# A change to a kernel

A Trainium2 kernel in Tile for eight cores. Each change is traced through the code before it is run; then its result is given, and at the end why.

## The inputs

From the reference program:

~~~python
kernel_name = 'mk_adaln_ffn_d2_seqx_r8_b6a31a'
~~~

The reference program's inputs, by name, type and shape, before any split over the cores:

~~~text
x: bfloat16 [8, 128, 128]
cond_1024: bfloat16 [8, 128]
L0_cond_Wx: bfloat16 [128, 128]
L0_cond_Wh: bfloat16 [128, 128]
L0_cond_b: bfloat16 [128]
L0_ffn_Wg: bfloat16 [16, 128]
L0_ffn_W1: bfloat16 [16, 128, 128]
L0_ffn_b1: bfloat16 [16, 128]
L0_ffn_W2: bfloat16 [16, 128, 128]
L0_ffn_b2: bfloat16 [16, 128]
L0_ffn_W3: bfloat16 [16, 128, 128]
L0_ffn_b3: bfloat16 [16, 128]
L1_cond_weight: bfloat16 [128, 128]
L1_ffn_W1: bfloat16 [512, 128]
L1_ffn_b1: bfloat16 [512]
L1_ffn_W2: bfloat16 [128, 512]
L1_ffn_b2: bfloat16 [128]
~~~

## The kernel

This version passes the check below.

~~~python
import concourse.bass as bass
import concourse.tile as tile
from concourse import mybir
from concourse.masks import make_identity
BF = mybir.dt.bfloat16
F16 = mybir.dt.float16
F32 = mybir.dt.float32
I16 = mybir.dt.int16
I32 = mybir.dt.int32
ACTF = mybir.ActivationFunctionType
ALU = mybir.AluOpType
AX = mybir.AxisListType
ET = mybir.EngineType
T = 128
D = 128
E = 16
H = 512
NCH = 4
CW = T // NCH
NA = 5
NB = 16
NP = 20
NI = 4
KL = NP + NI
TOL_LAST = 1.5 * 2.0 ** -10
TOL_MOE = 2.0 ** -8
def input_shard_spec():
    allc = ("core_a", "core_b", "hbm")
    return {"x": (allc, None, None), "cond_1024": (allc, None)}
def kernel(tc, ins, outs):
    nc = tc.nc
    sb = tc.tile_pool(name="sb", bufs=1)
    ps = tc.tile_pool(name="ps", bufs=1, space=bass.MemoryType.PSUM)
    with sb as sb, ps as ps:
        with tc.manual_schedule(engines={ET.PE, ET.Activation, ET.DVE, ET.SP, ET.Pool}):
            Kernel(tc, nc, ins, outs[0], sb, ps).run()
class Kernel:
    def __init__(self, tc, nc, ins, out, sb, ps):
        self.tc, self.nc, self.ins, self.out, self.sb, self.ps = tc, nc, ins, out, sb, ps
        self.bg = []
        self.bg2 = []
        self.npe = 0
        self.flip = 0
        self.credit = dict(PE=0.0, ACT=0.0, DVE=0.0)
    def bank(self, i, shape, dt, name):
        return self.ps.tile(shape, dt, tag=f"b{i ^ self.flip}", name=name)
    def t(self, shape, dt, name):
        return self.sb.tile(shape, dt, name=name, tag=name.rstrip("_"))
    def add(self, eng, cost, fn):
        self.bg.append((eng, cost, fn))
    def gap(self, n):
        self.bg.extend([("GAP", 0, None)] * n)
    def slot(self, pe=0.0, act=0.0, dve=0.0):
        c = self.credit
        for e, v in (("PE", pe), ("ACT", act), ("DVE", dve)):
            c[e] = min(c[e] + v, 250.0 if e != "PE" else 110.0)
        for bg in (self.bg, self.bg2):
            while bg:
                eng, cost, fn = bg[0]
                if eng == "GAP":
                    bg.pop(0)
                    break
                if eng == "ADD":
                    self.bg2.extend(fn)
                    bg.pop(0)
                    continue
                if c[eng] <= 0:
                    break
                c[eng] -= cost
                bg.pop(0)
                self.npe += eng == "PE"
                fn()
    def fill(self, q, n=128):
        b = self.B[0][:, 12:15, :] if q < 0 else self.A2[q]
        if b is None:
            return
        if q >= 0:
            b = b[:, 8:8 + n // CW, :]
        self.nc.tensor.matmul(b, lhsT=self.onesb[:], rhs=self.zer[:, 0:n].rearrange("p (a b) -> p a b", b=CW), start=False, stop=True, skip_group_check=True)
    def flush(self):
        for bg in (self.bg, self.bg2):
            while bg:
                eng, cost, fn = bg.pop(0)
                if eng == "ADD":
                    self.bg2.extend(fn)
                elif fn is not None:
                    fn()
    def run(self):
        nc = self.nc
        self.loads()
        self.recur()
        self.flip = 4
        self.moe(True)
        self.gather(True)
        with self.tc.If(self.okv < 2 * D):
            self.redo()
            self.gather(False)
    def loads(self):
        nc, ins, t = self.nc, self.ins, self.t
        sync, act, gp = nc.sync, nc.scalar, nc.gpsimd
        self.xn = t([T, D], BF, "xn")
        sync.dma_start(out=self.xn[:], in_=ins["x"][0])
        self.brow = t([128, D], BF, "brow")
        nc.vector.memset(self.brow[:], 0.0)
        self.wx = t([D, D], BF, "wx")
        act.dma_start(out=self.wx[:], in_=ins["L0_cond_Wx"][:, :])
        sync.dma_start(out=self.brow[0:1, :], in_=ins["L0_cond_b"].rearrange("(o d) -> o d", o=1))
        self.wh = t([D, D], BF, "wh")
        act.dma_start(out=self.wh[:], in_=ins["L0_cond_Wh"][:, :])
        act.preload_act_table_set("silu_and_others")
        self.ident = t([128, 128], BF, "ident")
        make_identity(nc, self.ident[:])
        self.condc = t([D, 1], BF, "condc")
        gp.dma_start(out=self.condc[:], in_=ins["cond_1024"].rearrange("o d -> d o"))
        self.zer = t([128, 128], BF, "zer")
        nc.vector.memset(self.zer[:], 0.0)
        self.hb = [t([D, T + 1], F16, f"hb{i}") for i in range(2)]
        self.dl = [t([D, T + 1], F16, f"dl{i}") for i in range(4)]
        for a in self.hb + self.dl:
            nc.vector.memset(a[:, 0:1], 0.0)
        self.onesb = t([128, 128], BF, "onesb")
        nc.vector.memset(self.onesb[:], 1.0)
        self.g12 = t([T, 12], F32, "g12")
        gp.memset(self.g12[:], 1e30)
        self.m20 = t([T, 20], F32, "m20")
        gp.memset(self.m20[:], 1e30)
        self.gg = t([T, H + 2], F32, "gg")
        gp.memset(self.gg[:, H:H + 2], 1e-5)
        self.hlp = t([T, 128], BF, "hlp")
        gp.memset(self.hlp[:], 0.0)
        self.cw = t([D, D], BF, "cw")
        sync.dma_start(out=self.cw[:], in_=ins["L1_cond_weight"][:, :])
        self.v2n = t([D, H], BF, "v2n")
        sync.dma_start(out=self.v2n[:], in_=ins["L1_ffn_W2"][:, :])
        self.v1T = t([128, H], BF, "v1T")
        sync.dma_start_transpose(out=self.v1T[:], in_=ins["L1_ffn_W1"][:, :])
        self.w1T = t([128, E, 128], BF, "w1T")
        self.w3T = t([128, E, 128], BF, "w3T")
        self.w2T = t([128, E, 128], BF, "w2T")
        self.wgT = t([D, E], BF, "wgT")
        self.b1n = t([128, 128], BF, "b1n")
        self.b3n = t([128, 128], BF, "b3n")
        for dst, nm in ((self.w1T, "L0_ffn_W1"), (self.w3T, "L0_ffn_W3"), (self.b1n, "L0_ffn_b1"), (self.b3n, "L0_ffn_b3"), (self.w2T, "L0_ffn_W2")):
            if nm[-2] == "b":
                gp.memset(dst[:], 0.0)
                sync.dma_start(out=dst[0:E, :], in_=ins[nm][:, :])
            else:
                sync.dma_start_transpose(out=dst[:].rearrange("p e b -> p (e b)"), in_=ins[nm].rearrange("e a b -> (e a) b"))
        sync.dma_start_transpose(out=self.wgT[:], in_=ins["L0_ffn_Wg"][:, :])
        self.b2n = t([128, 128], BF, "b2n")
        gp.memset(self.b2n[:], 0.0)
        self.wgb = t([T, 128], BF, "wgb")
        gp.memset(self.wgb[:], 0.0)
        sync.dma_start(out=self.b2n[0:E, :], in_=ins["L0_ffn_b2"][:, :])
        self.c1b = t([128, H], BF, "c1b")
        sync.dma_start(out=self.c1b[:], in_=ins["L1_ffn_b1"].rearrange("(o h) -> o h", o=1).broadcast_to([128, H]))
        self.c2b = t([128, D], BF, "c2b")
        gp.dma_start(out=self.c2b[:], in_=ins["L1_ffn_b2"].rearrange("(o h) -> o h", o=1).broadcast_to([128, D]))
    def recur(self):
        nc, t, bank = self.nc, self.t, self.bank
        wx, wh = self.wx, self.wh
        self.xT = xT = t([D, T], BF, "xT")
        whn = t([D, D], BF, "whn")
        NS = NA - 1
        nb = NB - NA
        n2 = NP - NB + 2
        B = self.B = [bank(4 + q, [D, 16, CW], F32, f"jb{q}") for q in range(NCH)]
        for q in range(NCH):
            nc.tensor.matmul(B[q][:], lhsT=self.zer[:], rhs=self.zer[:, 0:CW].unsqueeze(1).broadcast_to([128, 16, CW]), start=True, stop=True)
        xTp = bank(0, [D, T], BF, "xTp")
        nc.tensor.transpose(out=xTp[:], in_=self.xn[:], identity=self.ident[:])
        nc.vector.tensor_copy(out=xT[:], in_=xTp[:])
        xw = B[3][:, 12:16, :].rearrange("p a b -> p (a b)")
        A = [bank(q, [D, NS, CW], F32, f"ja{q}") for q in range(NCH)]
        nc.tensor.matmul(xw, lhsT=wx[:], rhs=xT[:], start=False, stop=True, skip_group_check=True)
        nc.tensor.matmul(xw, lhsT=self.brow[:], rhs=self.onesb[:], start=False, stop=True, skip_group_check=True)
        def fill_a(q):
            rhs = xT[:, q * CW:(q + 1) * CW].unsqueeze(1).broadcast_to([D, NS, CW])
            nc.tensor.matmul(A[q][:], lhsT=wx[:], rhs=rhs, start=True, stop=True)
            nc.tensor.matmul(A[q][:], lhsT=self.brow[:], rhs=self.onesb[:, 0:NS * CW], start=False, stop=True, skip_group_check=True)
            if q == 0:
                nc.tensor.matmul(A[0][:, :, 0], lhsT=wh[:], rhs=self.condc[:].broadcast_to([D, NS]), start=False, stop=True, skip_group_check=True)
        fill_a(0)
        fill_a(1)
        for q in range(NCH):
            nc.scalar.activation(out=self.hb[1][:, q * CW + 1:(q + 1) * CW + 1], in_=xw[:, q * CW:(q + 1) * CW], func=ACTF.Tanh)
        for q in range(NCH):
            nc.vector.tensor_copy(out=B[q][:, 0:nb, :], in_=xw[:, q * CW:(q + 1) * CW].unsqueeze(1).broadcast_to([D, nb, CW]))
        nc.vector.tensor_scalar(out=whn[:], in0=wh[:], scalar1=-1.0, scalar2=None, op0=ALU.mult)
        hb, dl = self.hb, self.dl
        self.A2 = A2 = [None] * NCH
        n2c = n2 * CW
        def refill(q, i):
            if i == 0:
                A2[q] = bank(q, [D, 16, CW], F32, f"jc{q}")
            n = n2 // 2
            o = A2[q][:, i // 2 * n:i // 2 * n + n, :]
            if i % 2 == 0:
                nc.tensor.matmul(o, lhsT=wx[:], rhs=xT[:, q * CW:(q + 1) * CW].unsqueeze(1).broadcast_to([D, n, CW]), start=(i == 0), stop=True, skip_group_check=True)
            else:
                nc.tensor.matmul(o, lhsT=self.brow[:], rhs=self.onesb[:, 0:CW].unsqueeze(1).broadcast_to([128, n, CW]), start=False, stop=True, skip_group_check=True)
                if q == 0:
                    nc.tensor.matmul(o[:, :, 0], lhsT=wh[:], rhs=self.condc[:].broadcast_to([D, n]), start=False, stop=True, skip_group_check=True)
        self.prep(lambda q: [("PE", 90, lambda i=i: refill(q, i)) for i in range(4)])
        self.H0 = H0 = hb[NP % 2]
        self.hm = H0[:, 1:T + 1]
        for k in range(2, NP + 1):
            if k == NB + 1:
                assert all(A2)
                self.experts(True)
            src, dst = hb[(k - 1) % 2], hb[k % 2]
            for q in range(NCH):
                pt, s = (A[q], k - 2) if k <= NA else (B[q], k - 1 - NA) if k <= NB else (A2[q], k - 1 - NB)
                if k == NA + 1 and q == 0:
                    nc.tensor.matmul(B[0][:, 0:nb, 0], lhsT=wh[:], rhs=self.condc[:].broadcast_to([D, nb]), start=False, stop=True, skip_group_check=True)
                if k == 2 and q > 1:
                    fill_a(q)
                nc.tensor.matmul(pt[:, s, :], lhsT=wh[:], rhs=src[:, q * CW:(q + 1) * CW], start=False, stop=True, skip_group_check=True)
                nc.scalar.activation(out=dst[:, q * CW + 1:(q + 1) * CW + 1], in_=pt[:, s, :], func=ACTF.Tanh)
                if k > NA:
                    n = self.npe
                    self.slot(pe=90, act=35, dve=119)
                    if self.npe == n and k <= NB:
                        self.fill(3, 96)
                elif k > 3:
                    self.fill(-1, 96)
        t32 = [[t([D, CW], F32, f"t32_{i}{q}") for q in range(NCH)] for i in range(2)]
        self.bg2.extend([("GAP", 0, None)] * 2)
        self.experts(False)
        for k in range(NP + 1, KL + 1):
            j = k - NP - 1
            for q in range(NCH):
                z = A2[q][:, n2 - 2 + j % 2, :]
                if j < 2:
                    nc.tensor.matmul(z, lhsT=wh[:], rhs=H0[:, q * CW:(q + 1) * CW], start=False, stop=True, skip_group_check=True)
                elif j > 2:
                    nc.tensor.matmul(z, lhsT=whn[:], rhs=dl[(k - 3) % 4][:, q * CW:(q + 1) * CW], start=False, stop=True, skip_group_check=True)
                if j > 0:
                    nc.tensor.matmul(z, lhsT=wh[:], rhs=dl[(k - 1) % 4][:, q * CW:(q + 1) * CW], start=False, stop=True, skip_group_check=True)
                tt = t32[k % 2][q]
                nc.scalar.activation(out=tt[:], in_=z, func=ACTF.Tanh)
                nc.vector.tensor_tensor(out=dl[k % 4][:, q * CW + 1:(q + 1) * CW + 1], in0=tt[:], in1=H0[:, q * CW + 1:(q + 1) * CW + 1], op=ALU.subtract)
                self.slot(pe=75, act=85, dve=70)
            if j < 3:
                self.silu(0, j, 1)
                if j > 0:
                    self.mul(0, j - 1)
        self.dK, self.dP = dl[KL % 4], dl[(KL - 1) % 4]
    def check(self):
        gp, t = self.nc.gpsimd, self.t
        dK = self.dK[:, 1:T + 1]
        c1 = t([D, T], F32, "c1")
        c2 = t([D, T], F32, "c2")
        self.ok = t([D, 2, T], BF, "ok")
        gp.tensor_tensor(out=c1[:], in0=dK, in1=self.dP[:, 1:T + 1], op=ALU.subtract)
        gp.tensor_tensor(out=c1[:], in0=c1[:], in1=c1[:], op=ALU.mult)
        gp.tensor_tensor(out=c2[:], in0=dK, in1=dK, op=ALU.mult)
        for i, (c, tol) in enumerate(((c1, TOL_LAST), (c2, TOL_MOE))):
            gp.tensor_scalar(out=self.ok[:, i, :], in0=c[:], scalar1=tol * tol, scalar2=None, op0=ALU.is_le)
    def redo(self):
        nc, t, bank = self.nc, self.t, self.bank
        H0, dK = self.H0, self.dK
        f32 = t([D, T], F32, "f32")
        def base():
            z = bank(0, [D, T], F32, "zf")
            nc.tensor.matmul(z[:], lhsT=self.brow[:], rhs=self.onesb[:], start=True, stop=False)
            nc.tensor.matmul(z[:], lhsT=self.wx[:], rhs=self.xT[:], start=False, stop=False)
            nc.tensor.matmul(z[:], lhsT=self.wh[:], rhs=H0[:, 0:T], start=False, stop=True)
            nc.tensor.matmul(z[:, 0:1], lhsT=self.wh[:], rhs=self.condc[:], start=False, stop=True, skip_group_check=True)
            return z
        with self.tc.For_i(0, T):
            z = base()
            nc.scalar.activation(out=H0[:, 1:T + 1], in_=z[:], func=ACTF.Tanh)
        nc.vector.memset(dK[:], 0.0)
        with self.tc.For_i(0, T):
            z = base()
            nc.tensor.matmul(z[:], lhsT=self.wh[:], rhs=dK[:, 0:T], start=False, stop=True, skip_group_check=True)
            nc.scalar.activation(out=f32[:], in_=z[:], func=ACTF.Tanh)
            nc.vector.tensor_tensor(out=dK[:, 1:T + 1], in0=f32[:], in1=H0[:, 1:T + 1], op=ALU.subtract)
        self.moe(False)
    def prep(self, refill):
        nc, t, bank = self.nc, self.t, self.bank
        v, gp = nc.vector, nc.gpsimd
        scale = 1.0 / (128.0 ** 0.5)
        ys = t([D, 1], F32, "ys")
        pr = t([D, D], F32, "pr")
        prs = t([D, D], BF, "prs")
        self.cwm = t([D, D], BF, "cwm")
        gp.tensor_scalar(out=ys[:], in0=self.condc[:], scalar1=scale, scalar2=None, op0=ALU.mult)
        gp.tensor_scalar(out=pr[:], in0=self.cw[:], scalar1=ys[:], scalar2=None, op0=ALU.mult)
        gp.tensor_tensor(out=prs[:], in0=pr[:], in1=pr[:], op=ALU.mult)
        dc = t([D, 1], F32, "dc")
        dp = t([D, 1], F32, "dp")
        mh = t([D, 1], F32, "mh")
        gp.memset(mh[:], -0.5)
        dgh = t([D, D], BF, "dgh")
        dgl = t([D, D], BF, "dgl")
        self.v2T = t([128, 4, D], BF, "v2T")
        w = [self.v2T[:].rearrange("p r d -> p (r d)"), self.v1T[:]]
        asum = t([128, 2], F32, "asum")
        hl = t([128, 4], BF, "hl")
        tmp = t([128, 2], F32, "tmp")
        self.ws = t([128, 2], F32, "ws")
        rw = self.rw = t([128, 2], F32, "rw")
        wi = t([128, 2, H], I16, "wi")
        p = {}
        def dmm():
            p["f"] = f = self.A2[0][:, 8:16, :].rearrange("p a b -> p (a b)")
            p["d"], p["m"], p["b"] = f[:, 0:1], f[:, 4:8], f[:, 128:256]
            nc.tensor.matmul(p["d"], lhsT=prs[:], rhs=self.onesb[:, 0:1], start=False, stop=True, skip_group_check=True)
        def dpow():
            v.tensor_scalar(out=dc[:], in0=p["d"], scalar1=1e-8, scalar2=None, op0=ALU.add)
            gp.tensor_tensor(out=dp[:], in0=dc[:], in1=mh[:], op=ALU.pow)
        def dbc(i):
            nc.tensor.matmul(p["b"], lhsT=self.onesb[:], rhs=(dgh, dgl)[i][:], start=False, stop=True, skip_group_check=True)
        def mm():
            nc.tensor.matmul(p["m"], lhsT=self.onesb[:], rhs=hl[:], start=False, stop=True, skip_group_check=True)
        def quant(i, h):
            self.add("DVE", 200, lambda: v.tensor_scalar(out=wi[:, i, h:h + 256], in0=w[i][:, h:h + 256], scalar1=rw[:, i:i + 1], scalar2=None, op0=ALU.mult))
            self.add("DVE", 135, lambda: v.tensor_scalar(out=w[i][:, h:h + 256], in0=wi[:, i, h:h + 256], scalar1=1.0, scalar2=-1.0, op0=ALU.min, op1=ALU.max))
        def tr(r):
            if r == 0:
                p["v"] = bank(1, [128, 4, D], BF, "v2p")
            nc.tensor.transpose(out=p["v"][:, r, :], in_=self.v2n[:, r * 128:(r + 1) * 128], identity=self.ident[:])
        self.bg.extend(refill(0))
        self.add("PE", 30, dmm)
        for r in range(4):
            self.add("PE", 107, lambda r=r: tr(r))
        self.add("ADD", 0, refill(3) + refill(2))
        self.add("DVE", 330, lambda: v.tensor_copy(out=self.v2T[:], in_=p["v"][:]))
        self.add("DVE", 70, dpow)
        self.add("ADD", 0, refill(1))
        for i in range(2):
            self.add("DVE", 600, lambda i=i: v.tensor_reduce(out=asum[:, i:i + 1], in_=w[i], axis=AX.X, op=ALU.add, apply_absolute_value=True))
        self.add("DVE", 70, lambda: v.tensor_copy(out=hl[:, 0:2], in_=asum[:]))
        self.add("DVE", 70, lambda: v.tensor_tensor(out=hl[:, 2:4], in0=asum[:], in1=hl[:, 0:2], op=ALU.subtract))
        self.add("DVE", 200, lambda: v.tensor_scalar(out=dgh[:], in0=self.ident[:], scalar1=dp[:], scalar2=None, op0=ALU.mult))
        self.add("DVE", 260, lambda: v.scalar_tensor_tensor(out=dgl[:], in0=self.ident[:], scalar=dp[:], in1=dgh[:], op0=ALU.mult, op1=ALU.subtract))
        self.gap(7)
        self.add("PE", 30, mm)
        self.gap(4)
        for i in range(2):
            self.add("PE", 107, lambda i=i: dbc(i))
        self.add("DVE", 70, lambda: v.tensor_reduce(out=tmp[:], in_=p["m"].rearrange("p (a b) -> p b a", b=2), axis=AX.X, op=ALU.add))
        self.add("DVE", 70, lambda: v.tensor_scalar(out=self.ws[:], in0=tmp[:], scalar1=1.0 / 65536.0, scalar2=1e-5, op0=ALU.mult, op1=ALU.max))
        self.add("DVE", 70, lambda: v.reciprocal(out=rw[:], in_=self.ws[:]))
        self.add("DVE", 260, lambda: v.tensor_tensor(out=self.cwm[:], in0=p["b"], in1=pr[:], op=ALU.mult))
        self.rw127 = t([128, 1], F32, "rw127")
        self.add("DVE", 70, lambda: v.tensor_scalar(out=self.rw127[:], in0=rw[:, 1:2], scalar1=127.0, scalar2=None, op0=ALU.mult))
        for i in range(2):
            quant(i, 0)
            quant(i, 256)
    def up(self, g, bk, whole=True):
        nc = self.nc
        u = [None, None]
        self.u[g] = u
        pres, mms = [], []
        for i, (bn, w) in enumerate(((self.b1n, self.w1T), (self.b3n, self.w3T))):
            n = 4 if whole else 1
            for j in range(0, 4, n):
                def pre(i=i, j=j, bn=bn):
                    if j == 0:
                        u[i] = self.bank(bk[i], [128, 4, T], F32, f"u{i}_{g}")
                    nc.tensor.matmul(u[i][:, j:j + n, :], lhsT=bn[:], rhs=self.ident[:, 4 * g + j:4 * g + j + n].unsqueeze(2).broadcast_to([128, n, T]), start=(j == 0), stop=True, skip_group_check=True)
                pres.append(pre)
            for j in range(4):
                def mm(i=i, j=j, w=w):
                    nc.tensor.matmul(u[i][:, j, :], lhsT=w[:, 4 * g + j, :], rhs=self.hm, start=False, stop=True, skip_group_check=True)
                mms.append(mm)
        return pres, mms
    def experts(self, first):
        if first:
            self.u = [None] * 4
            self.mm01 = []
            for g in range(2):
                pres, mms = self.up(g, (4 + 2 * g, 5 + 2 * g), False)
                self.mm01 += mms
                for f in pres:
                    self.bg2.append(("PE", 90, f))
        else:
            self.a1 = [self.t([128, 4, T], BF, f"a1_{g}") for g in range(4)]
            self.a2 = [self.t([128, 4, T], BF, f"a2_{g}") for g in range(4)]
            m = self.mm01
            for i in range(16):
                self.bg2.append(("PE", (110, 20, 20, 40)[i] if i < 4 else 75, m[i]))
    def silu(self, g, j=0, n=4):
        self.nc.scalar.activation(out=self.a1[g][:, j:j + n, :], in_=self.u[g][0][:, j:j + n, :], func=ACTF.Silu)
    def mul(self, g, j, n=1):
        self.nc.vector.tensor_tensor(out=self.a2[g][:, j:j + n, :], in0=self.u[g][1][:, j:j + n, :], in1=self.a1[g][:, j:j + n, :], op=ALU.mult)
    def moe(self, first):
        nc, t, bank = self.nc, self.t, self.bank
        v, a = nc.vector, nc.scalar
        g12, m20 = self.g12, self.m20
        if first:
            self.flush()
        else:
            for g in range(2):
                for fs in self.up(g, (2 * g, 2 * g + 1)):
                    for f in fs:
                        f()
        p2, m2 = self.up(2, (4, 5))
        p3, m3 = self.up(3, (7, 6))
        for f in p2[:1]:
            f()
        scp = bank(6, [T, E], F32, "scp")
        nc.tensor.matmul(scp[:], lhsT=self.H0[:, 1:T + 1], rhs=self.wgT[:], start=True, stop=False)
        for f in m2[:2]:
            f()
        nc.tensor.matmul(scp[:], lhsT=self.dK[:, 1:T + 1], rhs=self.wgT[:], start=False, stop=True)
        for f in m2[2:4] + p2[1:] + m2[4:] + p3[:1] + m3[:4]:
            f()
        a2, silu, mul = self.a2, self.silu, self.mul
        y = [None] * E
        ident = self.ident
        def down(g, *bks):
            e = -1
            for i, (bk, n) in enumerate(bks):
                yb = bank(bk, [T, n, D], F32, f"y_{g}{i}")
                for j in range(n):
                    e += 1
                    y[4 * g + e] = (yb, j)
                    nc.tensor.matmul(yb[:, j, :], lhsT=a2[g][:, e, :], rhs=self.w2T[:, 4 * g + e, :], start=(j == 0), stop=True, skip_group_check=True)
        if first:
            silu(0, 3, 1)
        else:
            silu(0)
            mul(0, 0, 2)
        u11 = t([128, 4, T], BF, "u11")
        a.copy(out=u11[:], in_=self.u[1][1][:])
        silu(1)
        v.tensor_reduce(out=g12[:, 0:4], in_=scp[:].rearrange("p (g k) -> p g k", k=4), axis=AX.X, op=ALU.max)
        xg = t([T, E], F32, "xg")
        v.tensor_scalar(out=xg[:], in0=scp[:], scalar1=1e-20, scalar2=None, op0=ALU.add)
        sg = t([T, E], F32, "sg")
        a.activation(out=sg[:], in_=xg[:], func=ACTF.Silu)
        nc.gpsimd.tensor_tensor(out=a2[1][:], in0=u11[:], in1=self.a1[1][:], op=ALU.mult)
        g8 = t([T, 8], F32, "g8")
        v.max(out=g8[:], in_=g12[:, 0:10])
        rx = t([T, E], F32, "rx")
        v.reciprocal(out=rx[:], in_=xg[:])
        gr = t([T, 10], F32, "gr")
        v.match_replace(out=gr[:], in_to_replace=g8[:], in_values=g12[:, 0:10], imm_value=2e30)
        mul(0, 2)
        v.scalar_tensor_tensor(out=m20[:, 0:16].rearrange("p (g k) -> p g k", k=4), in0=gr[:, 0:4].unsqueeze(2).broadcast_to([T, 4, 4]), scalar=1e30,
                               in1=scp[:].rearrange("p (g k) -> p g k", k=4), op0=ALU.subtract, op1=ALU.min)
        for f in p3[1:] + m3[4:]:
            f()
        s = t([T, E], F32, "s")
        v.tensor_tensor(out=s[:], in0=sg[:], in1=rx[:], op=ALU.mult)
        m8 = t([T, 8], F32, "m8")
        v.max(out=m8[:], in_=m20[:])
        mul(0, 3)
        silu(2)
        silu(3)
        u13 = t([128, 4, T], BF, "u13")
        a.copy(out=u13[:], in_=self.u[3][1][:])
        mr = t([T, 20], F32, "mr")
        v.match_replace(out=mr[:], in_to_replace=m8[:], in_values=m20[:], imm_value=2e30)
        mul(2, 0)
        down(0, (0, 4))
        wsel = t([T, E], F32, "wsel")
        wsum = t([T, 1], F32, "wsum")
        v.scalar_tensor_tensor(out=wsel[:], in0=mr[:, 0:16], scalar=1.5e30, in1=s[:], op0=ALU.is_ge, op1=ALU.mult, accum_out=wsum[:])
        mul(2, 1)
        wrs = t([T, 1], F32, "wrs")
        v.reciprocal(out=wrs[:], in_=wsum[:])
        wgt = t([T, E], F32, "wgt")
        v.tensor_scalar(out=wgt[:], in0=wsel[:], scalar1=wrs[:], scalar2=2.5, op0=ALU.mult, op1=ALU.mult)
        wgb = self.wgb
        nc.gpsimd.tensor_copy(out=wgb[:, 0:E], in_=wgt[:])
        nc.gpsimd.tensor_tensor(out=a2[3][:, 2:4, :], in0=u13[:, 2:4, :], in1=self.a1[3][:, 2:4, :], op=ALU.mult)
        if first:
            self.check()
        ysb = t([T, E, D], BF, "ysb")
        def ev_act(e):
            yb, j = y[e]
            a.activation(out=ysb[:, e, :], in_=yb[:, j, :], func=ACTF.Copy, scale=wgt[:, e:e + 1])
        def ev_dve(e, n):
            yb, j = y[e]
            v.tensor_tensor(out=ysb[:, e:e + n, :], in0=yb[:, j:j + n, :], in1=wgt[:, e:e + n].unsqueeze(2).broadcast_to([T, n, D]), op=ALU.mult)
        def acc(es, last=False):
            for e in es:
                nc.tensor.matmul(x1a[:], lhsT=ysb[:, e, :], rhs=ident[:], start=False, stop=last and e == es[-1])
        mul(2, 2, 2)
        v.tensor_tensor(out=a2[3][:, 0:2, :], in0=u13[:, 0:2, :], in1=self.a1[3][:, 0:2, :], op=ALU.mult)
        for e in range(3):
            ev_act(e)
        down(1, (2, 1), (6, 3))
        x1a = bank(3, [D, T], F32, "x1a")
        nc.tensor.matmul(x1a[:], lhsT=self.xn[:], rhs=ident[:], start=True, stop=False)
        down(2, (4, 4))
        wTp = bank(1, [128, T], BF, "wTp")
        nc.tensor.transpose(out=wTp[:], in_=wgb[:], identity=ident[:])
        wT = t([128, T], BF, "wT")
        a.copy(out=wT[:], in_=wTp[:])
        acc((0, 1))
        down(3, (7, 2), (5, 2))
        for e in (3, 4, 15, 14):
            ev_act(e)
        ev_dve(5, 3)
        ev_dve(8, 4)
        ev_dve(12, 2)
        nc.tensor.matmul(x1a[:], lhsT=self.b2n[:], rhs=wT[:], start=False, stop=False)
        acc((2, 5, 6, 7, 3, 8, 9, 10, 11, 4, 15, 12, 13, 14), last=True)
        a.preload_act_table_set("gelu_and_others")
        z = self.z = bank(0, [T, D + 1], F32, "z")
        v.memset(z[:, D:D + 1], 1e-5)
        self.x1T = t([D, T], BF, "x1T")
        v.tensor_copy(out=self.x1T[:], in_=x1a[:])
    def tail(self, cc):
        nc, t, bank = self.nc, self.t, self.bank
        v = nc.vector
        first = cc is not None
        x1T, ident, gg, z = self.x1T, self.ident, self.gg, self.z
        fb = bank(2, [128, 128], F32, "fb")
        def fill(n):
            for _ in range(n if first else 0):
                nc.tensor.matmul(fb[:], lhsT=ident[:], rhs=self.onesb[:], start=True, stop=True)
        nc.tensor.matmul(z[:, 0:D], lhsT=x1T[:], rhs=self.cwm[:], start=True, stop=True)
        if first:
            cnt = bank(6, [1, T], F32, "cnt")
            for i in range(2):
                nc.tensor.matmul(cnt[:], lhsT=self.onesb[:, 0:1], rhs=self.ok[:, i, :], start=(i == 0), stop=(i == 1))
            flag = t([1, 1], F32, "flag")
        x1p = bank(1, [T, D], F32, "x1q")
        nc.tensor.matmul(x1p[:], lhsT=x1T[:], rhs=ident[:], start=True, stop=True)
        fill(8)
        am1 = t([T, 1], F32, "am1")
        v.tensor_reduce(out=am1[:], in_=z[:], axis=AX.X, op=ALU.max, apply_absolute_value=True)
        r1 = t([T, 1], F32, "r1")
        v.reciprocal(out=r1[:], in_=am1[:])
        hlp = self.hlp
        nc.scalar.activation(out=hlp[:, 0:1], in_=r1[:], func=ACTF.Copy, scale=self.rw127[:])
        zi = t([T, D], I16, "zi")
        v.tensor_scalar(out=zi[:], in0=z[:, 0:D], scalar1=r1[:], scalar2=127.0, op0=ALU.mult, op1=ALU.mult)
        al = t([T, 1], F32, "al")
        v.scalar_tensor_tensor(out=al[:], in0=am1[:], scalar=1.0 / 127.0, in1=self.ws[:, 1:2], op0=ALU.mult, op1=ALU.mult)
        rows = bank(7, [128, T], F32, "rows")
        nc.tensor.matmul(rows[:], lhsT=hlp[:], rhs=ident[:], start=True, stop=True)
        zT_ps = bank(5, [D, T], BF, "zT_ps")
        nc.tensor.transpose(out=zT_ps[:], in_=zi[:].bitcast(BF), identity=ident[:])
        fill(4)
        rl = t([128, T], BF, "rl")
        nc.scalar.copy(out=rl[:], in_=rows[:])
        zqT = t([D, T], BF, "zqT")
        v.tensor_scalar(out=zqT[:], in0=zT_ps[:].bitcast(I16), scalar1=-128.0, scalar2=127.0, op0=ALU.max, op1=ALU.min)
        xb = t([T, D], F32, "xb")
        v.tensor_tensor(out=xb[:], in0=x1p[:], in1=self.c2b[:], op=ALU.add)
        if first:
            v.tensor_reduce(out=flag[:], in_=cnt[:], axis=AX.X, op=ALU.min)
            cc.remote_dma_broadcast_einops(self.flags[:], flag[:], remote_sem=cc.sems[0], repeat="R p f -> S p (R f)")
        cut = 176
        hp = [bank(3 + i, [T, c1 - c0], F32, f"hp{i}") for i, (c0, c1) in enumerate(((0, cut), (cut, H)))]
        for i, h in enumerate((slice(0, cut), slice(cut, H))):
            for w, x, st in ((rl, self.c1b, True), (zqT, self.v1T, False)):
                nc.tensor.matmul(hp[i][:], lhsT=w[:], rhs=x[:, h], start=st, stop=not st)
        for i, h in enumerate((slice(0, cut), slice(cut, H))):
            nc.scalar.activation(out=gg[:, h], in_=hp[i][:], func=ACTF.Gelu, scale=al[:])
        fill(18)
        v.tensor_reduce(out=gg[:, H:H + 1], in_=gg[:, 0:cut], axis=AX.X, op=ALU.max, apply_absolute_value=True)
        am2 = t([T, 1], F32, "am2")
        v.tensor_reduce(out=am2[:], in_=gg[:, cut:H + 2], axis=AX.X, op=ALU.max, apply_absolute_value=True)
        r2 = t([T, 1], F32, "r2")
        v.reciprocal(out=r2[:], in_=am2[:])
        be = t([T, 1], F32, "be")
        gi = t([T, 4, 128], I16, "gi")
        gqT = t([128, 4, T], BF, "gqT")
        op_ = bank(5, [T, D], F32, "op")
        gT = [bank(6, [128, 2, T], BF, "gT0"), bank(7, [128, 2, T], BF, "gT1")]
        for i in range(2):
            v.tensor_scalar(out=gi[:, 2 * i:2 * i + 2, :].rearrange("p a b -> p (a b)"), in0=gg[:, 256 * i:256 * i + 256], scalar1=r2[:], scalar2=127.0, op0=ALU.mult, op1=ALU.mult)
            for r in range(2 * i, 2 * i + 2):
                nc.tensor.transpose(out=gT[i][:, r % 2, :], in_=gi[:, r, :].bitcast(BF), identity=ident[:])
        v.scalar_tensor_tensor(out=be[:], in0=am2[:], scalar=1.0 / 127.0, in1=self.ws[:, 0:1], op0=ALU.mult, op1=ALU.mult)
        for i in range(2):
            v.tensor_scalar(out=gqT[:, 2 * i:2 * i + 2, :], in0=gT[i][:].bitcast(I16), scalar1=-128.0, scalar2=127.0, op0=ALU.max, op1=ALU.min)
            for r in (2 * i, 2 * i + 1):
                nc.tensor.matmul(op_[:], lhsT=gqT[:, r, :], rhs=self.v2T[:, r, :], start=(r == 0), stop=(r == 3))
        if first:
            self.mine = t([T, D], BF, "mine")
        v.scalar_tensor_tensor(out=self.mine[:], in0=op_[:], scalar=be[:], in1=xb[:], op0=ALU.mult, op1=ALU.add)
    def gather(self, first):
        nc, tc, t = self.nc, self.tc, self.t
        if first:
            self.every = t([T, 8, D], BF, "every")
            self.flags = t([1, 8], F32, "flags")
        every, flags = self.every, self.flags
        with tc.collective(replica_groups=[list(range(8))], shared_outs=[every[:], flags[:]] if first else [every[:]], sems=2 if first else 1) as cc:
            self.tail(cc if first else None)
            inc = cc.remote_dma_broadcast_einops(every[:], self.mine[:], remote_sem=cc.sems[-1], repeat="R (a b) f -> S (R a) b f", sizes=dict(b=8))
            cc.wait_inc(cc.sems[-1], inc, acquire=[every[:]])
            if first:
                cc.wait_inc(cc.sems[0], inc, acquire=[flags[:]])
        nc.sync.dma_start(out=self.out.rearrange("r (a b) f -> (r a) b f", b=8), in_=every[:])
        if first:
            okf = t([1, 1], I32, "okf")
            nc.vector.tensor_reduce(out=okf[:], in_=flags[:], axis=AX.X, op=ALU.min)
            self.okv = nc.values_load(okf[0:1, 0:1], min_val=0, max_val=2 * D)
~~~

## The check

Each version is built for the chip and then run in the instruction-level simulator with its race detector on. The run must end, and the outputs must be finite and agree with the reference within bounds. A version can fail by a data race, a semaphore race, a deadlock, NaN or inf, wrong values, a read of memory that it has not written, or a refusal by the build. The simulator fills memory that was never written with NaN and refuses most reads of bytes that still belong to an earlier tile. Tile gives a tile its slot at its first write; tiles of one tag take their slots in the order in which the code first writes them, while other ready work may be reordered; a deadlock over slots is found when the kernel is built.

## Change 1, to the kernel above

~~~diff
--- before.py
+++ after.py
@@ -524,24 +524,25 @@
             flag = t([1, 1], F32, "flag")
         x1p = bank(1, [T, D], F32, "x1q")
         nc.tensor.matmul(x1p[:], lhsT=x1T[:], rhs=ident[:], start=True, stop=True)
-        fill(8)
+        fill(5)
         am1 = t([T, 1], F32, "am1")
         v.tensor_reduce(out=am1[:], in_=z[:], axis=AX.X, op=ALU.max, apply_absolute_value=True)
         r1 = t([T, 1], F32, "r1")
         v.reciprocal(out=r1[:], in_=am1[:])
         hlp = self.hlp
-        nc.scalar.activation(out=hlp[:, 0:1], in_=r1[:], func=ACTF.Copy, scale=self.rw127[:])
+        v.reciprocal(out=hlp[:, 0:1], in_=am1[:])
         zi = t([T, D], I16, "zi")
         v.tensor_scalar(out=zi[:], in0=z[:, 0:D], scalar1=r1[:], scalar2=127.0, op0=ALU.mult, op1=ALU.mult)
         al = t([T, 1], F32, "al")
         v.scalar_tensor_tensor(out=al[:], in0=am1[:], scalar=1.0 / 127.0, in1=self.ws[:, 1:2], op0=ALU.mult, op1=ALU.mult)
         rows = bank(7, [128, T], F32, "rows")
         nc.tensor.matmul(rows[:], lhsT=hlp[:], rhs=ident[:], start=True, stop=True)
+        fill(3)
         zT_ps = bank(5, [D, T], BF, "zT_ps")
         nc.tensor.transpose(out=zT_ps[:], in_=zi[:].bitcast(BF), identity=ident[:])
         fill(4)
         rl = t([128, T], BF, "rl")
-        nc.scalar.copy(out=rl[:], in_=rows[:])
+        nc.scalar.activation(out=rl[:], in_=rows[:], func=ACTF.Copy, scale=self.rw127[:])
         zqT = t([D, T], BF, "zqT")
         v.tensor_scalar(out=zqT[:], in0=zT_ps[:].bitcast(I16), scalar1=-128.0, scalar2=127.0, op0=ALU.max, op1=ALU.min)
         xb = t([T, D], F32, "xb")
@@ -551,9 +552,12 @@
             cc.remote_dma_broadcast_einops(self.flags[:], flag[:], remote_sem=cc.sems[0], repeat="R p f -> S p (R f)")
         cut = 176
         hp = [bank(3 + i, [T, c1 - c0], F32, f"hp{i}") for i, (c0, c1) in enumerate(((0, cut), (cut, H)))]
-        for i, h in enumerate((slice(0, cut), slice(cut, H))):
-            for w, x, st in ((rl, self.c1b, True), (zqT, self.v1T, False)):
-                nc.tensor.matmul(hp[i][:], lhsT=w[:], rhs=x[:, h], start=st, stop=not st)
+        mid = 304
+        nc.tensor.matmul(hp[0][:], lhsT=rl[:], rhs=self.c1b[:, 0:cut], start=True, stop=False)
+        nc.tensor.matmul(hp[1][:, 0:mid - cut], lhsT=rl[:], rhs=self.c1b[:, cut:mid], start=True, stop=False, skip_group_check=True)
+        nc.tensor.matmul(hp[0][:], lhsT=zqT[:], rhs=self.v1T[:, 0:cut], start=False, stop=True)
+        nc.tensor.matmul(hp[1][:, mid - cut:], lhsT=rl[:], rhs=self.c1b[:, mid:H], start=False, stop=False, skip_group_check=True)
+        nc.tensor.matmul(hp[1][:], lhsT=zqT[:], rhs=self.v1T[:, cut:H], start=False, stop=True, skip_group_check=True)
         for i, h in enumerate((slice(0, cut), slice(cut, H))):
             nc.scalar.activation(out=gg[:, h], in_=hp[i][:], func=ACTF.Gelu, scale=al[:])
         fill(18)
~~~

### Trace

1. The hunks, in order.
- `fill(8)` becomes `fill(5)`: three fewer dummy matmuls into `fb` (bank 2, xor flip) before the `hlp` work.
- The ScalarE write of `hlp[:, 0:1]` (r1 times `rw127`) becomes `v.reciprocal(out=hlp[:, 0:1], in_=am1[:])`: VectorE, BF16 output, F32 input.
- `fill(3)` is added after the `rows` matmul and before the `zT_ps` transpose.
- `nc.scalar.copy(rl, rows)` becomes an activation Copy with `scale=self.rw127[:]`: reads PSUM tile `rows`, writes SBUF `rl`.
- The four `hp` matmuls become five: `hp[1]` has its bias part split at column `mid = 304`, and the order changes.

2. Banks. `self.flip` is 4 during the tail, so `bank(i)` gives tag `b{i^4}`. `fb` = b6, `x1q` = b5, `rows` = b3, `zT_ps` = b1, `hp0` = bank(3) = b7, `hp1` = bank(4) = b0, `cnt` = b2, `z` = b4. No tile is added and no tag changes. The order of first writes per tag: `fb` is still first written by the first `fill`; `rows` and `zT_ps` once each; `hp0` then `hp1` by the first two matmuls. With bufs=1 each tag's order is as before.

3. The fills. `fb` is written start=True, stop=True by TensorE and read by nobody. Moving three of them past `rows` leaves 5+3+4+18. Inside the redo gather `first` is False, so `range(0)` makes none, and `fb` is then never written; that was so before too. Does fill(3) wait on something that waits on it? It reads `ident` and `onesb`, both long written. The transpose that follows on the same queue needs `zi`, which depends on `r1` and `z`, not on the fills. No cycle.

4. `hlp` numerics. Before: hlp[:,0] = bf16(r1 · rw127), with rw127 = 127·rw[:,1]. Matmul with `ident` gives rows[m, n] = sum over k of hlp[k, m]·ident[k, n] = hlp[n, m]. So row 0 holds the scale of token n and rows 1..127 hold hlp's zero columns. Then `rl` is rows as BF16. After: hlp[:,0] = bf16(1/am1), rows row 0 = bf16(1/am1[n]), `rl` = bf16(rows·rw127[p]).

5. Question: is `rw127` per partition, and does partition 0 hold the same value as each token's partition? In the old version the multiplier is used at partition n (token); in the new at partition 0. `rw` comes from `ws`, from `tmp`, from `p["m"]`, made by `matmul(p["m"], lhsT=onesb, rhs=hl)`: an all-ones stationary 128×128 sums over k and gives every output partition the same sum. So `ws`, `rw` and `rw127` are equal on all partitions. Row 0 gets bf16(bf16(1/am1)·rw127): one additional BF16 rounding relative to the old value, at most about 2^-9 relative, on the bias term only. Rows 1..127 are 0·rw127 = 0, finite since `ws` is at least 1e-5.

6. Question: does the extra rounding break the bound? The bias contributes through `rl`·`c1b`, then scaled by `al` = am1/127·ws. The bias is restored as c1b·(1+e), with |e| up to about 2^-8 in place of 2^-9; `c1b` itself is BF16. A relative error of 0.4% on a bias ahead of a Gelu and a requantisation at 127 levels is under one quantisation step for any bias not much larger than the product term. Some `gi` values may flip by one step, as they may already under the old rounding. The exact tolerance is not printed; the BF16 output `mine` has 2^-9 rounding of its own. Likely within it.

7. Operands of the new instructions. `v.reciprocal(out=BF16 SBUF, in_=F32 SBUF)`: could a builder check object to low precision output? The check named is low-precision accumulation, and reciprocal is elementwise; the engine computes in FP32 and converts on write. `am1` is written by the VectorE reduce just before and read after `r1`'s reciprocal; Tile tracks that. `am1` cannot be zero: z column D is memset to 1e-5. `hlp` columns 1..127 come from the early `gp.memset`, and the WAW with column 0 is tracked.

8. `activation(out=rl, in_=rows, func=Copy, scale=rw127)`: the kernel already calls Copy with a [T,1] F32 `scale` in `ev_act` on a PSUM input, so this form lowers. `rw127` [128,1] F32 is written once in `prep`'s background queue, which `flush()` empties at the latest. Copy is in every table set according to the Trainium skill's ScalarE page, so the Gelu set stays. ScalarE reads b3 while VectorE reads b1: different banks.

9. The `hp` matmuls, with widths. `hp0` is [128,176], `hp1` is [128,336], 1344 bytes in one bank. `mid - cut` = 128; `hp[1][:, 128:]` has 208 columns, and c1b[:, 304:512] has 208. `hp[1][:, 0:128]` matches c1b[:, 176:304]. `hp[1][:]` matches v1T[:, 176:512]: 336.

10. `has_written` in b0. First matmul into `hp1`: start=True clears bits of the whole 2 KiB bank on all four quadrants (M = 128) and sets columns 0..127. Then the `hp0` matmul in b7 touches nothing in b0. Next, columns 128..335 with start=False: bits clear, so overwrite and set, as the PSUM page of the Trainium skill states for a matmul without `first_mm`. Then start=False over all 336: all bits set, accumulate. The sums are bias + product everywhere.

11. Question: does the simulator count columns 128..335 as an unwritten read? It follows the written bits; a clear bit means overwrite, so stale NaN or older data is not added. The same idiom appears in `down` (start only for j==0) and in `up`, where the bias matmul of j = 1..3 lands start=False in a bank cleared at j = 0. Both use `skip_group_check=True`, and so do all three `hp1` matmuls here.

12. `hp0` group: start=True/stop=False, then start=False/stop=True, with an `hp1` matmul in between in another bank. Its group check holds: two groups open at once are in different banks. The `hp1` opening matmul is stop=False with the check skipped, and the closing one is stop=True. No fault.

13. Bank users before `hp0`/`hp1`. b7 previously held `x1a` (bank 3), read by the `x1T` copy; b0 held bank(4) `y_20`/`y_21`, read by `ev_dve(8, 4)`. `hp1`'s first write now precedes the zqT product of `hp0`. Does it wait on something behind itself? It waits for `ysb` evacuations, which precede `x1a`'s last matmul and so are done before `x1T`. No cycle. Both Gelu activations follow all five matmuls and read complete regions; `al` is written earlier on VectorE.

14. Queue order across engines under manual scheduling. PE: rows, fill(3), transpose zT, fill(4), three `rl`/`zqT` matmuls. DVE: am1, r1, hlp, zi, al, zqT. ACT: rl, gelu. rows waits on hlp (DVE), rl on rows, zT on zi, zqT on zT. All edges run forward in program order, so no deadlock; the collective's instructions are unmoved.

15. Weighing. The riskiest new access is the `start=False` write of `hp[1][:, mid - cut:]`; it is closed by the preceding `start=True` write to the same bank, which clears its bits over all quadrants. The moved scale is closed by `lhsT=self.onesb[:]` in `mm()`, which makes `rw127` uniform. What remains is one added BF16 rounding of the bias scale against a bound that is not printed. The forecast is a pass.

Verdict before the run: it passes the check (chance of passing: 90 in 100).

### Result

The version was refused by the build.

~~~text
ValueError: Not accumulating in float32! This might be a precision bug. Fix or silence `with nc.allow_low_precision(reason=...):`
~~~

## Trying a fix

The message says that an instruction does not accumulate in float32; it names neither line nor operand. The change adds one new kind of output: `v.reciprocal(out=hlp[:, 0:1], in_=am1[:])` writes `hlp`, a BF tile. Every other reciprocal printed (`rw`, `rx`, `wrs`, `r1`, `r2`) and every `tensor_reduce` writes F32, and all those built before. The BF output of an `activation` with `func=ACTF.Copy` was also accepted, in `ev_act`. So the builder very likely applies its low-precision check to `reciprocal`, although it is elementwise; step 7 raised that check and dismissed it. A repair can take the reciprocal in F32 and round it in a separate instruction. `r1` already holds that F32 reciprocal, so a VectorE copy of it into `hlp` suffices. No other reciprocal needs mending.

~~~diff
--- before.py
+++ after.py
@@ -531,5 +531,5 @@
         v.reciprocal(out=r1[:], in_=am1[:])
         hlp = self.hlp
-        v.reciprocal(out=hlp[:, 0:1], in_=am1[:])
+        v.tensor_copy(out=hlp[:, 0:1], in_=r1[:])
         zi = t([T, D], I16, "zi")
         v.tensor_scalar(out=zi[:], in0=z[:, 0:D], scalar1=r1[:], scalar2=127.0, op0=ALU.mult, op1=ALU.mult)
~~~

The copy from F32 to BF has the form of the one into `hl[:, 0:2]`, which builds. It stays on VectorE, leaves the scale `rw127` in the `rl` activation, and adds no tile or bank. Its only new dependence is on `r1`, written just before. Risks that the refusal may have hidden are the extra BF rounding of the bias scale and the split group in `hp[1]`; the written bits favour the latter, so a pass is expected. Chance of passing: 91 in 100.

The patched version passed the check.

The run confirms that the reciprocal's output type was the fault; the extra rounding and the split `hp[1]` group passed only together, and the patched version was not run on a chip. The patch meets the builder's rule and gives up nothing: `hlp` still gets the rounded reciprocal from VectorE. It removes no fault that a chip is known to meet. VectorE computes in FP32, as its page in the Trainium skill states, so the refused instruction should have written the same rounded value. One statement is false: not every `tensor_reduce` writes F32, as `okf = t([1, 1], I32, "okf")` takes an I32 minimum. No other place needs mending.

## Why change 1 failed

The message points to the rule: outside `nc.allow_low_precision(...)`, the builder rejects the bfloat16 output of this reciprocal. The I32 minimum in `okf` builds. The passing run shows that the rule covers an elementwise reciprocal and leaves a rounding `tensor_copy` alone. Before the change, a ScalarE activation wrote the narrow column, so the operation mattered, not the narrow output alone. The build refuses the failing version, so no program exists.

The trace in hindsight. Step 7 went wrong. It closed its question with "The check named is low-precision accumulation, and reciprocal is elementwise". That took the check's name for its scope; no printed line says that the check looks only at reductions. With the scope unknown, the suspicion should have stayed open, and step 15 should have ranked it above the rounding.

Steps 5 and 6 took one BF16 rounding as 2^-9 relative, which is too small by half. A bfloat16 keeps eight significant bits, so one rounding can reach about 2^-8 and two about 2^-7, or 0.8%; the patched version passed with that rounding all the same. Two slips changed nothing: step 13 names a `y_21` that does not exist, since `down(2, (4, 4))` makes one tile, and step 14 counts three `rl`/`zqT` matmuls where the diff has five. The trace named no second fault.

To carry over. When a change moves a VectorE reciprocal onto a bfloat16 output, expect the builder's "accumulating in float32" check, which covers this elementwise operation too; take the reciprocal in F32 and round it with a copy. Compare the output dtype with those of the same operation elsewhere in the kernel.
